# Hot-table lookup: all hot ids kept resident in SBUF, and ScalarE one-hot planes built in place

A Trainium2 kernel in raw Bass, reviewed for correctness before it was run.

## The reference

~~~python
import numpy as np
import jax
import jax.numpy as jnp
def _softmax(x, axis=-1):
    return jax.nn.softmax(x, axis=axis)
def _gelu(x):
    return jax.nn.gelu(x, approximate=True)
def _silu(x):
    return jax.nn.silu(x)
def _sigmoid(x):
    return jax.nn.sigmoid(x)
def _layernorm(x, axis=-1, eps=1e-05):
    m = jnp.mean(x, axis=axis, keepdims=True)
    v = jnp.var(x, axis=axis, keepdims=True)
    return (x - m) / jnp.sqrt(v + eps)
def _scatter_add(tgt, idx, src, axis=0):
    return tgt.at[idx].add(src)
def _segment_sum(src, seg, n):
    return jax.ops.segment_sum(src, seg, n)
kernel_name = 'mk_dlrm_tower_d1_rec_r8_a74ac0'
def setup_inputs(seed: int=0):
    np.random.seed(seed)
    _w = jnp.asarray
    def _rec_inputs():
        import jax
        import jax.numpy as jnp
        _tk = jax.random.key(seed)
        ids = jnp.stack([jax.random.randint(jax.random.fold_in(_tk, 200 + f), (512,), 0, v, jnp.int32) for f, v in enumerate([1000, 125000, 12500, 1000, 1250, 12500, 12500, 1000, 1250, 1000, 12500, 12500, 1000, 1250, 1250, 1000, 1000, 12500, 1000, 12500, 1250, 1000, 12500, 1000, 1250, 1250])], axis=1)
        tbl_0 = 0.05 * jax.random.normal(jax.random.fold_in(_tk, 500 + 0), (1000, 128), jnp.float32)
        tbl_1 = 0.05 * jax.random.normal(jax.random.fold_in(_tk, 500 + 1), (125000, 128), jnp.float32)
        tbl_2 = 0.05 * jax.random.normal(jax.random.fold_in(_tk, 500 + 2), (12500, 128), jnp.float32)
        tbl_3 = 0.05 * jax.random.normal(jax.random.fold_in(_tk, 500 + 3), (1000, 128), jnp.float32)
        tbl_4 = 0.05 * jax.random.normal(jax.random.fold_in(_tk, 500 + 4), (1250, 128), jnp.float32)
        tbl_5 = 0.05 * jax.random.normal(jax.random.fold_in(_tk, 500 + 5), (12500, 128), jnp.float32)
        tbl_6 = 0.05 * jax.random.normal(jax.random.fold_in(_tk, 500 + 6), (12500, 128), jnp.float32)
        tbl_7 = 0.05 * jax.random.normal(jax.random.fold_in(_tk, 500 + 7), (1000, 128), jnp.float32)
        tbl_8 = 0.05 * jax.random.normal(jax.random.fold_in(_tk, 500 + 8), (1250, 128), jnp.float32)
        tbl_9 = 0.05 * jax.random.normal(jax.random.fold_in(_tk, 500 + 9), (1000, 128), jnp.float32)
        tbl_10 = 0.05 * jax.random.normal(jax.random.fold_in(_tk, 500 + 10), (12500, 128), jnp.float32)
        tbl_11 = 0.05 * jax.random.normal(jax.random.fold_in(_tk, 500 + 11), (12500, 128), jnp.float32)
        tbl_12 = 0.05 * jax.random.normal(jax.random.fold_in(_tk, 500 + 12), (1000, 128), jnp.float32)
        tbl_13 = 0.05 * jax.random.normal(jax.random.fold_in(_tk, 500 + 13), (1250, 128), jnp.float32)
        tbl_14 = 0.05 * jax.random.normal(jax.random.fold_in(_tk, 500 + 14), (1250, 128), jnp.float32)
        tbl_15 = 0.05 * jax.random.normal(jax.random.fold_in(_tk, 500 + 15), (1000, 128), jnp.float32)
        tbl_16 = 0.05 * jax.random.normal(jax.random.fold_in(_tk, 500 + 16), (1000, 128), jnp.float32)
        tbl_17 = 0.05 * jax.random.normal(jax.random.fold_in(_tk, 500 + 17), (12500, 128), jnp.float32)
        tbl_18 = 0.05 * jax.random.normal(jax.random.fold_in(_tk, 500 + 18), (1000, 128), jnp.float32)
        tbl_19 = 0.05 * jax.random.normal(jax.random.fold_in(_tk, 500 + 19), (12500, 128), jnp.float32)
        tbl_20 = 0.05 * jax.random.normal(jax.random.fold_in(_tk, 500 + 20), (1250, 128), jnp.float32)
        tbl_21 = 0.05 * jax.random.normal(jax.random.fold_in(_tk, 500 + 21), (1000, 128), jnp.float32)
        tbl_22 = 0.05 * jax.random.normal(jax.random.fold_in(_tk, 500 + 22), (12500, 128), jnp.float32)
        tbl_23 = 0.05 * jax.random.normal(jax.random.fold_in(_tk, 500 + 23), (1000, 128), jnp.float32)
        tbl_24 = 0.05 * jax.random.normal(jax.random.fold_in(_tk, 500 + 24), (1250, 128), jnp.float32)
        tbl_25 = 0.05 * jax.random.normal(jax.random.fold_in(_tk, 500 + 25), (1250, 128), jnp.float32)
        _rk = jax.random.fold_in(_tk, 7)
        r_dense_x = -0.000514642 + 1.00011 * jax.random.normal(jax.random.fold_in(_rk, 101), (512, 128), jnp.float32)
        W_top1 = 0.0456912 * jax.random.normal(jax.random.fold_in(_tk, 801), (479, 512), jnp.float32)
        W_top2 = 0.0441942 * jax.random.normal(jax.random.fold_in(_tk, 802), (512, 256), jnp.float32)
        W_top3 = 0.0625 * jax.random.normal(jax.random.fold_in(_tk, 803), (256, 1), jnp.float32)
        b_top1 = jnp.zeros((512,), jnp.float32)
        b_top2 = jnp.zeros((256,), jnp.float32)
        return (r_dense_x, ids, tbl_0, tbl_1, tbl_2, tbl_3, tbl_4, tbl_5, tbl_6, tbl_7, tbl_8, tbl_9, tbl_10, tbl_11, tbl_12, tbl_13, tbl_14, tbl_15, tbl_16, tbl_17, tbl_18, tbl_19, tbl_20, tbl_21, tbl_22, tbl_23, tbl_24, tbl_25, W_top1, b_top1, W_top2, b_top2, W_top3)
    r_dense_x, ids, tbl_0, tbl_1, tbl_2, tbl_3, tbl_4, tbl_5, tbl_6, tbl_7, tbl_8, tbl_9, tbl_10, tbl_11, tbl_12, tbl_13, tbl_14, tbl_15, tbl_16, tbl_17, tbl_18, tbl_19, tbl_20, tbl_21, tbl_22, tbl_23, tbl_24, tbl_25, W_top1, b_top1, W_top2, b_top2, W_top3 = _rec_inputs()
    def _L0_rec_setup():
        import jax, jax.numpy as jnp
        import numpy as np
        F = 26
        D = 128
        B = 2048
        _TRIU_I, _TRIU_J = np.triu_indices(F + 1, k=1)
        _TRIU_I = jnp.asarray(_TRIU_I)
        _TRIU_J = jnp.asarray(_TRIU_J)
        key = jax.random.key(seed)
        k1, k2 = jax.random.split(key)
        sparse_x = jax.random.normal(k1, (B, F, D), dtype=jnp.float32)
        dense_x = jax.random.normal(k2, (B, D), dtype=jnp.float32)
        return {'sparse_x': sparse_x, 'dense_x': dense_x}
    _L0_rec_all = _L0_rec_setup()
    _L0_rec_in = {k: v for k, v in _L0_rec_all.items() if k in ()}
    del _L0_rec_all
    return {'r_dense_x': r_dense_x, 'ids': ids, 'tbl_0': tbl_0, 'tbl_1': tbl_1, 'tbl_2': tbl_2, 'tbl_3': tbl_3, 'tbl_4': tbl_4, 'tbl_5': tbl_5, 'tbl_6': tbl_6, 'tbl_7': tbl_7, 'tbl_8': tbl_8, 'tbl_9': tbl_9, 'tbl_10': tbl_10, 'tbl_11': tbl_11, 'tbl_12': tbl_12, 'tbl_13': tbl_13, 'tbl_14': tbl_14, 'tbl_15': tbl_15, 'tbl_16': tbl_16, 'tbl_17': tbl_17, 'tbl_18': tbl_18, 'tbl_19': tbl_19, 'tbl_20': tbl_20, 'tbl_21': tbl_21, 'tbl_22': tbl_22, 'tbl_23': tbl_23, 'tbl_24': tbl_24, 'tbl_25': tbl_25, 'W_top1': W_top1, 'b_top1': b_top1, 'W_top2': W_top2, 'b_top2': b_top2, 'W_top3': W_top3}
def reference(r_dense_x, ids, tbl_0, tbl_1, tbl_2, tbl_3, tbl_4, tbl_5, tbl_6, tbl_7, tbl_8, tbl_9, tbl_10, tbl_11, tbl_12, tbl_13, tbl_14, tbl_15, tbl_16, tbl_17, tbl_18, tbl_19, tbl_20, tbl_21, tbl_22, tbl_23, tbl_24, tbl_25, W_top1, b_top1, W_top2, b_top2, W_top3):
    import jax
    import jax.numpy as jnp
    def _L0_rec_ref(sparse_x, dense_x):
        import jax, jax.numpy as jnp
        import numpy as np
        F = 26
        D = 128
        B = 2048
        _TRIU_I, _TRIU_J = np.triu_indices(F + 1, k=1)
        _TRIU_I = jnp.asarray(_TRIU_I)
        _TRIU_J = jnp.asarray(_TRIU_J)
        combined = jnp.concatenate([sparse_x, dense_x[:, None, :]], axis=1)
        interact = jnp.einsum('bfd,bgd->bfg', combined, combined)
        return interact[:, _TRIU_I, _TRIU_J]
    e = jnp.stack([tbl_0[ids[:, 0]], tbl_1[ids[:, 1]], tbl_2[ids[:, 2]], tbl_3[ids[:, 3]], tbl_4[ids[:, 4]], tbl_5[ids[:, 5]], tbl_6[ids[:, 6]], tbl_7[ids[:, 7]], tbl_8[ids[:, 8]], tbl_9[ids[:, 9]], tbl_10[ids[:, 10]], tbl_11[ids[:, 11]], tbl_12[ids[:, 12]], tbl_13[ids[:, 13]], tbl_14[ids[:, 14]], tbl_15[ids[:, 15]], tbl_16[ids[:, 16]], tbl_17[ids[:, 17]], tbl_18[ids[:, 18]], tbl_19[ids[:, 19]], tbl_20[ids[:, 20]], tbl_21[ids[:, 21]], tbl_22[ids[:, 22]], tbl_23[ids[:, 23]], tbl_24[ids[:, 24]], tbl_25[ids[:, 25]]], axis=1)
    z = _L0_rec_ref(e, r_dense_x)
    z = z.reshape(z.shape[0], -1)
    h = jnp.concatenate([z, r_dense_x], axis=1)
    h = jnp.maximum(h @ W_top1 + b_top1, 0.0)
    h = jnp.maximum(h @ W_top2 + b_top2, 0.0)
    y = h @ W_top3
    return y
_drawn_inputs = setup_inputs
def setup_inputs(seed=0):
    import zlib
    import numpy as np
    out = dict(_drawn_inputs(seed))
    spreads = {'b_top1': (0.0, 0.1), 'b_top2': (0.0, 0.1)}
    factors = {}
    for name, (base, spread) in spreads.items():
        noise = np.random.default_rng([zlib.crc32(name.encode()), seed]).standard_normal(out[name].shape)
        drawn = base * np.exp(spread * noise) if base else spread * noise
        out[name] = jnp.asarray(drawn.astype(out[name].dtype))
    for name, factor in factors.items():
        out[name] = (out[name] * factor).astype(out[name].dtype)
    return out
~~~

## The kernel before

This version passed the check below.

~~~python
from contextlib import ExitStack
import concourse.bass as bass
from concourse import mybir
BATCH, DIM, TABLES = 512, 128, 26
P = 128
TILES = BATCH // P
FEATS = TABLES + 1
SUB = 32
GROUP = P // SUB
ROWS = (1000, 125000, 12500, 1000, 1250, 12500, 12500, 1000, 1250, 1000, 12500, 12500, 1000,
        1250, 1250, 1000, 1000, 12500, 1000, 12500, 1250, 1000, 12500, 1000, 1250, 1250)
HOT_ROWS = min(ROWS)
LOOKS = 8
HOT_P = HOT_ROWS // LOOKS
HOT = 8
HOT_TABLES = [f for f in range(TABLES) if ROWS[f] == HOT_ROWS][:HOT]
COLD_TABLES = [f for f in range(TABLES) if f not in HOT_TABLES]
COLD = len(COLD_TABLES)
ORDER = HOT_TABLES + COLD_TABLES + [TABLES]
BLOCK = 4
BLOCKS = -(-(COLD + 1) // BLOCK)
GRAM_ROWS = SUB * (GROUP - 1) + FEATS
ROUND = 8
ROUNDS = SUB // ROUND
REACH = TABLES // 2
WIDE = FEATS + REACH
CHUNK_F = 9
PAIR_CHUNKS = FEATS // CHUNK_F
CHUNK = CHUNK_F * REACH
TURN = CHUNK_F + REACH
K1 = PAIR_CHUNKS + 1
HID1, HID2 = 512, 256
N1, N2 = HID1 // P, HID2 // P
BUFS = 2
ACT_LOOKS = 2
DVE_LOOKS = LOOKS - ACT_LOOKS
def tower(nc, ids, hot_ids, dense, hot_tables, tables, w1, b1, w2, b2, w3, out):
    f32, f32r, i32 = mybir.dt.float32, mybir.dt.float32r, mybir.dt.int32
    ACT, ALU = mybir.ActivationFunctionType, mybir.AluOpType
    with ExitStack() as ctx:
        def sb(name, shape, dt=f32):
            return ctx.enter_context(nc.sbuf_tensor(name, shape, dt))
        def ps(name, shape):
            return ctx.enter_context(nc.psum_tensor(name, shape, f32))
        def sem(name):
            return ctx.enter_context(nc.semaphore(name))
        row_of = sb("row_of", [HOT_P, LOOKS])
        hot_ids_now = [sb(f"hot_ids_now{v}", [HOT_P, BATCH], i32) for v in range(BUFS)]
        distance = [sb(f"distance{v}", [HOT_P, ACT_LOOKS, BATCH]) for v in range(BUFS)]
        table = [sb(f"table{v}", [HOT_P, LOOKS, DIM]) for v in range(BUFS)]
        table_hi = [sb(f"table_hi{v}", [HOT_P, LOOKS, DIM], f32r) for v in range(BUFS)]
        table_lo = [sb(f"table_lo{v}", [HOT_P, LOOKS, DIM], f32r) for v in range(BUFS)]
        onehot = [sb(f"onehot{v}", [HOT_P, LOOKS, BATCH], f32r) for v in range(BUFS)]
        ids_all = sb("ids_all", [P, TILES, COLD], i32)
        emb = sb("emb", [P, TILES, COLD + 1, DIM])
        feats_t = sb("feats_t", [P, TILES, SUB, GROUP, SUB])
        dense_t = sb("dense_t", [P, 2, P])
        gram = sb("gram", [P, FEATS, SUB])
        turned = sb("turned", [P, WIDE, SUB])
        pairs = sb("pairs", [P, FEATS, REACH])
        pairs_t = sb("pairs_t", [P, PAIR_CHUNKS, P])
        h1 = sb("h1", [P, N1, P])
        h2 = sb("h2", [P, N2, P])
        y_all = sb("y_all", [P, TILES])
        w1_sb = sb("w1_sb", [P, K1, HID1])
        w2_sb = sb("w2_sb", [P, N1, HID2])
        w3_sb = sb("w3_sb", [P, N2])
        b1_sb = sb("b1_sb", [P, N1])
        b2_sb = sb("b2_sb", [P, N2])
        ident = sb("ident", [P, P])
        block_ps = [ps(f"block_ps{k}", [P, BLOCK, P]) for k in range(2)]
        gram_ps = [ps(f"gram_ps{k}", [P, ROUND, P]) for k in range(2)]
        back_ps = ps("back_ps", [P, PAIR_CHUNKS + 1, P])
        y_ps = back_ps[:, PAIR_CHUNKS, 0:1]
        mlp_ps = ps("mlp_ps", [P, N1, P])
        last_back_ps = [back_ps[:, 0, :], block_ps[0][:, 0, :], block_ps[1][:, 0, :]]
        last_h1_ps = [gram_ps[n // 2][:, (n % 2) * BLOCK, :] for n in range(N1)]
        last_h2_ps = [mlp_ps[:, 0, :], block_ps[1][:, 1, :]]
        last_y_ps = block_ps[0][:, 1, 0:1]
        look_ps = [gram_ps[0][:, 4 * v:4 * v + 4, :].rearrange("d t p -> d (t p)") for v in range(BUFS)]
        row_of_set, gram_blank = sem("row_of_set"), sem("gram_blank")
        table_in = [sem(f"table_in{v}") for v in range(BUFS)]
        hot_ids_in = [sem(f"hot_ids_in{v}") for v in range(BUFS)]
        measured = sem("measured")
        hi_ready, lo_ready = sem("hi_ready"), sem("lo_ready")
        dve_onehots, act_onehots = sem("dve_onehots"), sem("act_onehots")
        looked_up = sem("looked_up")
        emptying, looked_ready = sem("emptying"), sem("looked_ready")
        ids_in, dense_in = sem("ids_in"), sem("dense_in")
        rows_in = [[sem(f"rows_in{t}_{q}") for q in range(BLOCKS)] for t in range(TILES)]
        weights_in, biases_in = sem("weights_in"), sem("biases_in")
        ident_blank, ident_set, pads_set = sem("ident_blank"), sem("ident_set"), sem("pads_set")
        blocks_up = sem("blocks_up")
        dve_blocks, act_blocks = sem("dve_blocks"), sem("act_blocks")
        rounds_up = sem("rounds_up")
        dve_rounds, act_rounds = sem("dve_rounds"), sem("act_rounds")
        turned_ready, packed = sem("turned_ready"), sem("packed")
        back_up, pairs_ready = sem("back_up"), sem("pairs_ready")
        h1_up, h1_ready = sem("h1_up"), sem("h1_ready")
        h2_up, h2_ready = sem("h2_up"), sem("h2_ready")
        y_up, y_ready = sem("y_up"), sem("y_ready")
        last_packed = [sem(f"last_packed{c}") for c in range(PAIR_CHUNKS)]
        last_back_up = sem("last_back_up")
        last_pairs_ready = [sem(f"last_pairs_ready{c}") for c in range(PAIR_CHUNKS)]
        last_h1_up, last_h1_ready = sem("last_h1_up"), sem("last_h1_ready")
        last_h2_up = sem("last_h2_up")
        last_h2_ready = [sem(f"last_h2_ready{m}") for m in range(N2)]
        stored = sem("stored")
        DB, AB = (BLOCKS + 1) // 2, BLOCKS // 2
        DVE_DIAGONAL, ACT_DIAGONAL = range(GROUP // 2), range(GROUP // 2, GROUP)
        def places(q):
            return range(BLOCK * q, min(BLOCK * (q + 1), COLD + 1))
        def spread(q, t):
            n = len(places(q))
            return (feats_t[:, t, :, :, HOT + BLOCK * q:HOT + BLOCK * q + n].rearrange("d g s f -> d s g f"),
                    block_ps[q % 2][:, 0:n, :].rearrange("d f (s g) -> d s g f", g=SUB))
        def diagonal(r, s):
            rows = slice(SUB * s, SUB * s + FEATS)
            return (gram[rows, :, ROUND * r:ROUND * (r + 1)].rearrange("f j g -> f g j"),
                    gram_ps[r % 2][rows, :, FEATS * s:FEATS * (s + 1)])
        def pairs_of(first, last):
            f, n = CHUNK_F * first, CHUNK_F * (last - first)
            whole = turned[:, :, :]
            return (pairs[:, f:f + n, :],
                    bass.AP(whole.tensor, whole.offset + SUB + (SUB + 1) * f,
                            [list(whole.ap[0]), [SUB + 1, n], [SUB, REACH]]))
        block = ctx.enter_context(nc.Block())
        @block.sync
        def _(sp):
            def load_table(j):
                sp.dma_start(table[j % BUFS][:, :, :], hot_tables[j]).then_inc(table_in[j % BUFS], 16)
            def load_hot_ids(j):
                sp.dma_start(hot_ids_now[j % BUFS][:, :], hot_ids[j:j + 1, :].to_broadcast((HOT_P, BATCH))
                             ).then_inc(hot_ids_in[j % BUFS], 16)
            load_hot_ids(0)
            load_table(0)
            load_table(1)
            load_hot_ids(1)
            for j in range(BUFS, HOT):
                sp.wait_ge(lo_ready, j - BUFS + 1)
                load_table(j)
                sp.wait_ge(dve_onehots, DVE_LOOKS * (j - BUFS + 1))
                sp.wait_ge(measured, j - BUFS + 1)
                load_hot_ids(j)
            sp.dma_start(emb[:, :, COLD, :], dense).then_inc(dense_in, 16)
            for dst, src in ((b1_sb, b1), (b2_sb, b2)):
                sp.dma_start(dst[:], src).then_inc(biases_in, 16)
            for dst, src in ((w1_sb, w1), (w2_sb, w2), (w3_sb, w3)):
                sp.dma_start(dst[:], src).then_inc(weights_in, 16)
            sp.wait_ge(y_ready, TILES)
            sp.dma_start(out.rearrange("(p t) n -> p (t n)", t=TILES), y_all[:, :]).then_inc(stored, 16)
            sp.wait_ge(stored, 16)
        @block.gpsimd
        def _(pool):
            nc.gpsimd.iota(row_of[:, :], [[1, LOOKS]], base=0, channel_multiplier=LOOKS,
                           allow_small_or_imprecise_dtypes=True).then_inc(row_of_set, 1)
            pool.wait_ge(ident_blank, 1)
            nc.gpsimd.affine_select(out=ident[:, :], in_=ident[:, :], compare_op=ALU.not_equal, fill=1.0,
                                    base=0, pattern=[[-1, P]], channel_multiplier=1).then_inc(ident_set, 1)
            pool.wait_ge(ids_in, 16)
            for t in range(TILES):
                for n in range(COLD):
                    nc.gpsimd.indirect_dma_start(
                        emb[:, t, n, :], None, tables[n],
                        bass.IndirectOffsetOnAxis(ap=ids_all[:, t, n:n + 1], axis=0),
                    ).then_inc(rows_in[t][n // BLOCK], 16)
        @block.vector
        def _(dve):
            nc.vector.memset(ident[:, :], 0.0).then_inc(ident_blank, 1)
            nc.vector.memset(gram[:, :, :], 0.0).then_inc(gram_blank, 1)
            def pads(tiles):
                nc.vector.memset(feats_t[:, tiles, :, :, FEATS:SUB], 0.0).then_inc(pads_set, 1)
            pads(slice(0, TILES // 2))
            dve.wait_ge(row_of_set, 1)
            FIRST, REST = range(DVE_LOOKS // 2), range(DVE_LOOKS // 2, DVE_LOOKS)
            def onehots(v, n, cs):
                dve.wait_ge(hot_ids_in[v], 16 * (n + 1))
                dve.wait_ge(looked_up, BUFS * n + v + 1)
                for c in cs:
                    nc.vector.tensor_scalar(onehot[v][:, c, :], hot_ids_now[v][:, :],
                                            row_of[:, c:c + 1], None, ALU.is_equal).then_inc(dve_onehots, 1)
            def low_part(v, n):
                dve.wait_ge(looked_up, BUFS * n + v + 1)
                dve.wait_ge(hi_ready, BUFS * n + v + 1)
                nc.vector.tensor_tensor(table_lo[v][:, :, :], table[v][:, :, :],
                                        table_hi[v][:, :, :].bitcast(f32), ALU.subtract).then_inc(lo_ready, 1)
            onehots(0, 0, FIRST)
            onehots(0, 0, REST)
            low_part(0, 0)
            onehots(1, 0, FIRST)
            low_part(1, 0)
            onehots(1, 0, REST)
            with dve.Fori(1, HOT // BUFS) as i:
                for v in range(BUFS):
                    onehots(v, i, FIRST)
                    low_part(v, i)
                    onehots(v, i, REST)
            pads(slice(TILES // 2, TILES))
            def blocks(t, qs):
                for q in qs:
                    dve.wait_ge(blocks_up, BLOCKS * t + q + 1)
                    dst, src = spread(q, t)
                    last = nc.vector.tensor_copy(dst, src)
                    if COLD in places(q):
                        last = nc.vector.tensor_copy(dense_t[:, t % 2, :], block_ps[q % 2][:, COLD % BLOCK, :])
                    last.then_inc(dve_blocks, 1)
            def gram_round(t, r):
                dve.wait_ge(rounds_up, ROUNDS * t + r + 1)
                for s in DVE_DIAGONAL:
                    dst, src = diagonal(r, s)
                    last = nc.vector.tensor_copy(dst, src)
                last.then_inc(dve_rounds, 1)
            def turn_first(t):
                dve.wait_ge(act_rounds, ROUNDS * (t + 1))
                dve.wait_ge(dve_rounds, ROUNDS * (t + 1))
                nc.vector.transpose(turned[:, 1:TURN, :], gram[:, 1:TURN, :]).then_inc(turned_ready, 1)
            def turn_rest(t):
                nc.vector.transpose(turned[:, TURN:FEATS, :], gram[:, TURN:FEATS, :])
                nc.vector.transpose(turned[:, FEATS:WIDE, :], gram[:, 0:REACH, :]).then_inc(turned_ready, 1)
            def layer2(t):
                dve.wait_ge(h2_up, t + 1)
                for m in range(N2):
                    last = nc.vector.tensor_scalar(h2[:, m, :], mlp_ps[:, m, :], b2_sb[:, m:m + 1], 0.0,
                                                   ALU.add, ALU.max)
                last.then_inc(h2_ready, 1)
            def layer3(t):
                dve.wait_ge(y_up, t + 1)
                nc.vector.tensor_copy(y_all[:, t:t + 1], y_ps).then_inc(y_ready, 1)
            dve.wait_ge(biases_in, 16 * 2)
            dve.wait_ge(gram_blank, 1)
            blocks(0, range(0, BLOCKS, 2))
            for t in range(TILES):
                for r in range(ROUNDS):
                    gram_round(t, r)
                turn_first(t)
                if 0 < t < TILES - 1:
                    layer2(t - 1)
                turn_rest(t)
                if t + 1 < TILES:
                    blocks(t + 1, [0])
                    if t > 0:
                        layer3(t - 1)
                    blocks(t + 1, range(2, BLOCKS, 2))
            dve.wait_ge(turned_ready, 2 * TILES)
            dst, src = pairs_of(1, 2)
            nc.vector.tensor_copy(dst, src).then_inc(last_packed[1], 1)
            layer2(TILES - 2)
            dve.wait_ge(last_back_up, 2)
            nc.vector.tensor_copy(pairs_t[0:CHUNK, 1, :], last_back_ps[1][0:CHUNK, :]).then_inc(last_pairs_ready[1], 1)
            layer3(TILES - 2)
            dve.wait_ge(last_h2_up, 1)
            nc.vector.tensor_scalar(h2[:, 0, :], last_h2_ps[0], b2_sb[:, 0:1], 0.0,
                                    ALU.add, ALU.max).then_inc(last_h2_ready[0], 1)
            dve.wait_ge(y_up, TILES)
            nc.vector.tensor_copy(y_all[:, TILES - 1:TILES], last_y_ps).then_inc(y_ready, 1)
        @block.scalar
        def _(act):
            act.sem_inc(looked_ready, BUFS)
            def high_part(v, n):
                act.wait_ge(table_in[v], 16 * (n + 1))
                act.wait_ge(looked_up, BUFS * n + v + 1)
                nc.scalar.copy(table_hi[v][:, :, :], table[v][:, :, :]).then_inc(hi_ready, 1)
            def measure(v, n):
                act.wait_ge(hot_ids_in[v], 16 * (n + 1))
                for k in range(ACT_LOOKS):
                    c = DVE_LOOKS + k
                    last = nc.scalar.activation(distance[v][:, k, :], hot_ids_now[v][:, :], ACT.Abs,
                                                bias=row_of[:, c:c + 1], scale=-1.0)
                last.then_inc(measured, 1)
            def onehots(v, n):
                act.wait_ge(measured, BUFS * n + v + 1)
                nc.scalar.activation(onehot[v][:, DVE_LOOKS:LOOKS, :], distance[v][:, :, :], ACT.Relu,
                                     bias=1.0, scale=-1.0).then_inc(act_onehots, 1)
            def empty(v, n):
                j = BUFS * n + v
                act.wait_ge(looked_up, BUFS + j + 1)
                act.sem_inc(emptying, 1)
                dst = feats_t[:, :, :, :, bass.ds(j, 1)].rearrange("d t g s f -> d (t f) s g")
                nc.scalar.copy(dst, look_ps[v].rearrange("d (t s g) -> d t s g", t=TILES, s=GROUP)
                               ).then_inc(looked_ready, 1)
            act.dma_start(ids_all[:, :, :], ids).then_inc(ids_in, 16)
            nc.scalar.preload_act_table(ACT.Relu)
            act.wait_ge(row_of_set, 1)
            measure(0, 0)
            onehots(0, 0)
            high_part(0, 0)
            high_part(1, 0)
            measure(1, 0)
            onehots(1, 0)
            with act.Fori(1, HOT // BUFS) as i:
                for v in range(BUFS):
                    measure(v, i)
                    high_part(v, i)
                    empty(v, i - 1)
                    onehots(v, i)
            empty(0, HOT // BUFS - 1)
            def blocks(t, qs):
                for q in qs:
                    act.wait_ge(blocks_up, BLOCKS * t + q + 1)
                    dst, src = spread(q, t)
                    nc.scalar.copy(dst, src).then_inc(act_blocks, 1)
            def gram_round(t, r):
                act.wait_ge(rounds_up, ROUNDS * t + r + 1)
                if r == 0 and t > 0:
                    act.wait_ge(turned_ready, 2 * t)
                for s in ACT_DIAGONAL:
                    dst, src = diagonal(r, s)
                    last = nc.scalar.copy(dst, src)
                last.then_inc(act_rounds, 1)
            def pack(t):
                act.wait_ge(turned_ready, 2 * (t + 1))
                nc.scalar.copy(*pairs_of(0, PAIR_CHUNKS)).then_inc(packed, 1)
            def back(t):
                act.wait_ge(back_up, t + 1)
                nc.scalar.copy(pairs_t[0:CHUNK, :, :], back_ps[0:CHUNK, 0:PAIR_CHUNKS, :]
                               ).then_inc(pairs_ready, 1)
            def layer1(t):
                act.wait_ge(h1_up, t + 1)
                for n in range(N1):
                    last = nc.scalar.activation(h1[:, n, :], mlp_ps[:, n, :], ACT.Relu, bias=b1_sb[:, n:n + 1])
                last.then_inc(h1_ready, 1)
            act.wait_ge(biases_in, 16 * 2)
            act.wait_ge(gram_blank, 1)
            blocks(0, range(1, BLOCKS, 2))
            empty(1, HOT // BUFS - 1)
            for t in range(TILES):
                gram_round(t, 0)
                if t > 0:
                    layer1(t - 1)
                for r in range(1, ROUNDS):
                    gram_round(t, r)
                if t + 1 < TILES:
                    blocks(t + 1, [1])
                if t + 1 < TILES:
                    pack(t)
                    back(t)
                    blocks(t + 1, range(3, BLOCKS, 2))
            act.wait_ge(turned_ready, 2 * TILES - 1)
            nc.scalar.copy(*pairs_of(0, 1)).then_inc(last_packed[0], 1)
            act.wait_ge(turned_ready, 2 * TILES)
            nc.scalar.copy(*pairs_of(2, 3)).then_inc(last_packed[2], 1)
            for c in (0, 2):
                act.wait_ge(last_back_up, c + 1)
                nc.scalar.copy(pairs_t[0:CHUNK, c, :], last_back_ps[c][0:CHUNK, :]).then_inc(last_pairs_ready[c], 1)
            for n in range(N1):
                act.wait_ge(last_h1_up, n + 1)
                nc.scalar.activation(h1[:, n, :], last_h1_ps[n], ACT.Relu,
                                     bias=b1_sb[:, n:n + 1]).then_inc(last_h1_ready, 1)
            act.wait_ge(last_h2_up, 2)
            nc.scalar.activation(h2[:, 1, :], last_h2_ps[1], ACT.Relu, bias=b2_sb[:, 1:2]).then_inc(last_h2_ready[1], 1)
        @block.tensor
        def _(pe):
            def look_high(v, n, cs):
                j = BUFS * n + v
                for c in cs:
                    if c == 0:
                        pe.wait_ge(looked_ready, j + 1)
                        pe.wait_ge(hi_ready, j + 1)
                    if c < DVE_LOOKS:
                        pe.wait_ge(dve_onehots, DVE_LOOKS * j + c + 1)
                    elif c == DVE_LOOKS:
                        pe.wait_ge(act_onehots, j + 1)
                    nc.tensor.matmul(look_ps[v], table_hi[v][:, c, :], onehot[v][:, c, :],
                                     start=(c == 0), stop=False)
            def look_low(v, n, cs):
                for c in cs:
                    if c == 0:
                        pe.wait_ge(lo_ready, BUFS * n + v + 1)
                    last = nc.tensor.matmul(look_ps[v], table_lo[v][:, c, :], onehot[v][:, c, :],
                                            start=False, stop=(c == LOOKS - 1))
                if LOOKS - 1 in cs:
                    last.then_inc(looked_up, 1)
            FIRST, REST = range(DVE_LOOKS), range(DVE_LOOKS, LOOKS)
            def look_up(v, n):
                look_high(v, n, FIRST)
                look_low(v, n, FIRST)
                look_high(v, n, REST)
                look_low(v, n, REST)
            def blocks(t, qs):
                for q in qs:
                    pe.wait_ge(rows_in[t][q], 16 * sum(n < COLD for n in places(q)))
                    if q % 2 == 0 and DB * t + q // 2 > 0:
                        pe.wait_ge(dve_blocks, DB * t + q // 2)
                    if q % 2 == 1 and AB * t + q // 2 > 0:
                        pe.wait_ge(act_blocks, AB * t + q // 2)
                    for n in places(q):
                        last = nc.tensor.transpose(block_ps[q % 2][:, n % BLOCK, :], emb[:, t, n, :], ident[:, :])
                    last.then_inc(blocks_up, 1)
            def gram_rounds(t):
                pe.wait_ge(dve_blocks, DB * (t + 1))
                pe.wait_ge(act_blocks, AB * (t + 1))
                for r in range(ROUNDS):
                    before = ROUNDS * t + r - 2
                    if t == 0 and r == 0:
                        pe.wait_ge(looked_ready, BUFS + HOT)
                    elif before >= 0:
                        pe.wait_ge(dve_rounds, before + 1)
                        pe.wait_ge(act_rounds, before + 1)
                    for k in range(ROUND):
                        g = ROUND * r + k
                        four = feats_t[:, t, g, :, :].rearrange("d s f -> d (s f)")[:, 0:GRAM_ROWS]
                        last = nc.tensor.matmul(gram_ps[r % 2][0:GRAM_ROWS, k, 0:GROUP * FEATS], four,
                                                feats_t[:, t, g, :, 0:FEATS], start=True, stop=True)
                    last.then_inc(rounds_up, 1)
            def back(t):
                if t > 0:
                    pe.wait_ge(pairs_ready, t)
                    pe.wait_ge(y_ready, t)
                pe.wait_ge(packed, t + 1)
                for c in range(PAIR_CHUNKS):
                    last = nc.tensor.transpose(back_ps[0:CHUNK, c, :], pairs[:, CHUNK_F * c:CHUNK_F * (c + 1), :],
                                               ident[:, :])
                last.then_inc(back_up, 1)
            def layer1_dense(t):
                if t > 0:
                    pe.wait_ge(h2_ready, t)
                for n in range(N1):
                    nc.tensor.matmul(mlp_ps[:, n, :], w1_sb[:, PAIR_CHUNKS, P * n:P * (n + 1)], dense_t[:, t % 2, :],
                                     start=(n == 0), stop=False, skip_group_check=True)
            def layer1_pairs(t, ns):
                pe.wait_ge(pairs_ready, t + 1)
                for n in ns:
                    for c in range(PAIR_CHUNKS):
                        last = nc.tensor.matmul(mlp_ps[:, n, :], w1_sb[0:CHUNK, c, P * n:P * (n + 1)],
                                                pairs_t[0:CHUNK, c, :], start=False, stop=(c == PAIR_CHUNKS - 1),
                                                skip_group_check=True)
                if N1 - 1 in ns:
                    last.then_inc(h1_up, 1)
            def layer2(t):
                pe.wait_ge(h1_ready, t + 1)
                for m in range(N2):
                    for n in range(N1):
                        last = nc.tensor.matmul(mlp_ps[:, m, :], w2_sb[:, n, P * m:P * (m + 1)], h1[:, n, :],
                                                start=(n == 0), stop=(n == N1 - 1))
                last.then_inc(h2_up, 1)
            def layer3(t):
                pe.wait_ge(h2_ready, t + 1)
                for m in range(N2):
                    last = nc.tensor.matmul(y_ps, h2[:, m, :], w3_sb[:, m:m + 1],
                                            start=(m == 0), stop=(m == N2 - 1))
                last.then_inc(y_up, 1)
            pe.sem_inc(looked_up, BUFS)
            with pe.Fori(0, HOT // BUFS - 1) as i:
                for v in range(BUFS):
                    look_up(v, i)
            pe.wait_ge(ident_set, 1)
            pe.wait_ge(dense_in, 16)
            look_up(0, HOT // BUFS - 1)
            blocks(0, [0, 1])
            look_high(1, HOT // BUFS - 1, FIRST)
            look_low(1, HOT // BUFS - 1, FIRST)
            blocks(0, [2, 3])
            look_high(1, HOT // BUFS - 1, REST)
            blocks(0, range(4, BLOCKS))
            look_low(1, HOT // BUFS - 1, REST)
            pe.wait_ge(pads_set, 2)
            for t in range(TILES - 1):
                gram_rounds(t)
                if t > 0:
                    layer2(t - 1)
                blocks(t + 1, [0, 1])
                if t > 0:
                    layer3(t - 1)
                else:
                    pe.wait_ge(weights_in, 16 * 3)
                layer1_dense(t)
                blocks(t + 1, [2])
                back(t)
                blocks(t + 1, [3])
                layer1_pairs(t, range(N1 // 2))
                blocks(t + 1, range(4, BLOCKS))
                layer1_pairs(t, range(N1 // 2, N1))
            gram_rounds(TILES - 1)
            layer2(TILES - 2)
            def last_back(c):
                pe.wait_ge(last_packed[c], 1)
                nc.tensor.transpose(last_back_ps[c][0:CHUNK, :], pairs[:, CHUNK_F * c:CHUNK_F * (c + 1), :],
                                    ident[:, :]).then_inc(last_back_up, 1)
            last_back(0)
            pe.wait_ge(dve_rounds, ROUNDS * TILES)
            pe.wait_ge(act_rounds, ROUNDS * TILES)
            for n in range(N1):
                nc.tensor.matmul(last_h1_ps[n], w1_sb[:, PAIR_CHUNKS, P * n:P * (n + 1)],
                                 dense_t[:, (TILES - 1) % 2, :], start=True, stop=False)
            for c in range(1, PAIR_CHUNKS):
                last_back(c)
            def pairs_products(n, c):
                last = nc.tensor.matmul(last_h1_ps[n], w1_sb[0:CHUNK, c, P * n:P * (n + 1)], pairs_t[0:CHUNK, c, :],
                                        start=False, stop=(c == PAIR_CHUNKS - 1))
                if c == PAIR_CHUNKS - 1:
                    last.then_inc(last_h1_up, 1)
            for c in range(PAIR_CHUNKS - 1):
                pe.wait_ge(last_pairs_ready[c], 1)
                for n in range(N1):
                    pairs_products(n, c)
            pe.wait_ge(last_pairs_ready[PAIR_CHUNKS - 1], 1)
            layer3(TILES - 2)
            for n in range(N1 + 2):
                if n < N1:
                    pairs_products(n, PAIR_CHUNKS - 1)
                if n >= 2:
                    pe.wait_ge(last_h1_ready, n - 1)
                    for m in range(N2):
                        last = nc.tensor.matmul(last_h2_ps[m], w2_sb[:, n - 2, P * m:P * (m + 1)], h1[:, n - 2, :],
                                                start=(n == 2), stop=(n == N1 + 1))
                        if n == N1 + 1:
                            last.then_inc(last_h2_up, 1)
            for m in range(N2):
                pe.wait_ge(last_h2_ready[m], 1)
                last = nc.tensor.matmul(last_y_ps, h2[:, m, :], w3_sb[:, m:m + 1], start=(m == 0), stop=(m == N2 - 1))
            last.then_inc(y_up, 1)
def kernel(**inputs):
    import numpy as np
    import concourse.bacc as bacc
    from concourse.bass_utils import run_bass_kernel_spmd
    at = {}
    for i in range(FEATS):
        for j in range(i + 1, FEATS):
            at[i, j] = len(at)
    w_top1 = np.asarray(inputs["W_top1"])
    w1 = np.zeros((K1, P, HID1), w_top1.dtype)
    for f in range(FEATS):
        for delta in range(1, REACH + 1):
            i, j = sorted((ORDER[f], ORDER[(f + delta) % FEATS]))
            w1[f // CHUNK_F, (f % CHUNK_F) * REACH + delta - 1] = w_top1[at[i, j]]
    w1[PAIR_CHUNKS] = w_top1[len(at):]
    def chunks(a, n):
        return np.ascontiguousarray(np.asarray(a).reshape(n, P, -1).transpose(1, 0, 2))
    ids = np.asarray(inputs["ids"]).reshape(P, TILES, TABLES)
    arrays = {
        "ids": np.ascontiguousarray(ids[:, :, COLD_TABLES]),
        "hot_ids": np.ascontiguousarray(ids[:, :, HOT_TABLES].transpose(2, 1, 0)).reshape(HOT, BATCH),
        "dense": np.ascontiguousarray(inputs["r_dense_x"]).reshape(P, TILES, DIM),
        "w1": np.ascontiguousarray(w1.transpose(1, 0, 2)),
        "b1": chunks(inputs["b_top1"], N1).reshape(P, N1),
        "w2": chunks(inputs["W_top2"], N1),
        "b2": chunks(inputs["b_top2"], N2).reshape(P, N2),
        "w3": chunks(inputs["W_top3"], N2).reshape(P, N2),
    }
    for f in range(TABLES):
        shape = (HOT_P, LOOKS, DIM) if f in HOT_TABLES else (ROWS[f], DIM)
        arrays[f"tbl_{f}"] = np.ascontiguousarray(inputs[f"tbl_{f}"]).reshape(shape)
    nc = bacc.Bacc("TRN2", target_bir_lowering=False, num_devices=1)
    ap = {name: nc.dram_tensor(name, a.shape, mybir.dt.from_np(a.dtype), kind="ExternalInput").ap()
          for name, a in arrays.items()}
    out = nc.dram_tensor("out", (BATCH, 1), mybir.dt.float32, kind="ExternalOutput").ap()
    tower(nc, ap["ids"], ap["hot_ids"], ap["dense"], [ap[f"tbl_{f}"] for f in HOT_TABLES],
          [ap[f"tbl_{f}"] for f in COLD_TABLES], ap["w1"], ap["b1"], ap["w2"], ap["b2"], ap["w3"], out)
    return run_bass_kernel_spmd(nc, [arrays], core_ids=[0]).results[0]["out"]
~~~

## The change

The hot-table ids are no longer streamed row by row into two alternating buffers. Two broadcast DMAs load them into `hot_ids_all`, the first row alone so that work starts early and the other seven together, and the lookup loops pick row `j` with `bass.ds(j, 1)`. This drops the per-row waits from the sync queue, which then only paces the table loads. The `distance` scratch goes too: ScalarE writes the absolute distance straight into its two planes of `onehot[v]` and turns them into one-hots in place.

~~~diff
--- before.py
+++ after.py
@@ -44,10 +44,9 @@
             return ctx.enter_context(nc.psum_tensor(name, shape, f32))
         def sem(name):
             return ctx.enter_context(nc.semaphore(name))
         row_of = sb("row_of", [HOT_P, LOOKS])
-        hot_ids_now = [sb(f"hot_ids_now{v}", [HOT_P, BATCH], i32) for v in range(BUFS)]
-        distance = [sb(f"distance{v}", [HOT_P, ACT_LOOKS, BATCH]) for v in range(BUFS)]
+        hot_ids_all = sb("hot_ids_all", [HOT_P, HOT, BATCH], i32)
         table = [sb(f"table{v}", [HOT_P, LOOKS, DIM]) for v in range(BUFS)]
         table_hi = [sb(f"table_hi{v}", [HOT_P, LOOKS, DIM], f32r) for v in range(BUFS)]
         table_lo = [sb(f"table_lo{v}", [HOT_P, LOOKS, DIM], f32r) for v in range(BUFS)]
         onehot = [sb(f"onehot{v}", [HOT_P, LOOKS, BATCH], f32r) for v in range(BUFS)]
@@ -79,14 +78,14 @@
         last_y_ps = block_ps[0][:, 1, 0:1]
         look_ps = [gram_ps[0][:, 4 * v:4 * v + 4, :].rearrange("d t p -> d (t p)") for v in range(BUFS)]
         row_of_set, gram_blank = sem("row_of_set"), sem("gram_blank")
         table_in = [sem(f"table_in{v}") for v in range(BUFS)]
-        hot_ids_in = [sem(f"hot_ids_in{v}") for v in range(BUFS)]
-        measured = sem("measured")
+        first_ids_in, hot_ids_in = sem("first_ids_in"), sem("hot_ids_in")
+        measuring, measured = sem("measuring"), sem("measured")
         hi_ready, lo_ready = sem("hi_ready"), sem("lo_ready")
         dve_onehots, act_onehots = sem("dve_onehots"), sem("act_onehots")
         looked_up = sem("looked_up")
-        emptying, looked_ready = sem("emptying"), sem("looked_ready")
+        comparing, emptying, looked_ready = sem("comparing"), sem("emptying"), sem("looked_ready")
         ids_in, dense_in = sem("ids_in"), sem("dense_in")
         rows_in = [[sem(f"rows_in{t}_{q}") for q in range(BLOCKS)] for t in range(TILES)]
         weights_in, biases_in = sem("weights_in"), sem("biases_in")
         ident_blank, ident_set, pads_set = sem("ident_blank"), sem("ident_set"), sem("pads_set")
@@ -128,21 +127,20 @@
         @block.sync
         def _(sp):
             def load_table(j):
                 sp.dma_start(table[j % BUFS][:, :, :], hot_tables[j]).then_inc(table_in[j % BUFS], 16)
-            def load_hot_ids(j):
-                sp.dma_start(hot_ids_now[j % BUFS][:, :], hot_ids[j:j + 1, :].to_broadcast((HOT_P, BATCH))
-                             ).then_inc(hot_ids_in[j % BUFS], 16)
-            load_hot_ids(0)
+            def load_hot_ids(js, signal):
+                n = len(js)
+                sp.dma_start(hot_ids_all[:, js[0]:js[0] + n, :].rearrange("p j b -> p (j b)"),
+                             hot_ids[js[0]:js[0] + n, :].rearrange("j b -> (j b)").unsqueeze(0)
+                             .to_broadcast((HOT_P, n * BATCH))).then_inc(signal, 16)
+            load_hot_ids(range(0, 1), first_ids_in)
             load_table(0)
             load_table(1)
-            load_hot_ids(1)
+            load_hot_ids(range(1, HOT), hot_ids_in)
             for j in range(BUFS, HOT):
                 sp.wait_ge(lo_ready, j - BUFS + 1)
                 load_table(j)
-                sp.wait_ge(dve_onehots, DVE_LOOKS * (j - BUFS + 1))
-                sp.wait_ge(measured, j - BUFS + 1)
-                load_hot_ids(j)
             sp.dma_start(emb[:, :, COLD, :], dense).then_inc(dense_in, 16)
             for dst, src in ((b1_sb, b1), (b2_sb, b2)):
                 sp.dma_start(dst[:], src).then_inc(biases_in, 16)
             for dst, src in ((w1_sb, w1), (w2_sb, w2), (w3_sb, w3)):
@@ -173,21 +171,24 @@
             pads(slice(0, TILES // 2))
             dve.wait_ge(row_of_set, 1)
             FIRST, REST = range(DVE_LOOKS // 2), range(DVE_LOOKS // 2, DVE_LOOKS)
             def onehots(v, n, cs):
-                dve.wait_ge(hot_ids_in[v], 16 * (n + 1))
-                dve.wait_ge(looked_up, BUFS * n + v + 1)
+                j = BUFS * n + v
+                dve.wait_ge(looked_up, j + 1)
+                dve.sem_inc(comparing, 1)
                 for c in cs:
-                    nc.vector.tensor_scalar(onehot[v][:, c, :], hot_ids_now[v][:, :],
+                    nc.vector.tensor_scalar(onehot[v][:, c:c + 1, :], hot_ids_all[:, bass.ds(j, 1), :],
                                             row_of[:, c:c + 1], None, ALU.is_equal).then_inc(dve_onehots, 1)
             def low_part(v, n):
                 dve.wait_ge(looked_up, BUFS * n + v + 1)
                 dve.wait_ge(hi_ready, BUFS * n + v + 1)
                 nc.vector.tensor_tensor(table_lo[v][:, :, :], table[v][:, :, :],
                                         table_hi[v][:, :, :].bitcast(f32), ALU.subtract).then_inc(lo_ready, 1)
+            dve.wait_ge(first_ids_in, 16)
             onehots(0, 0, FIRST)
             onehots(0, 0, REST)
             low_part(0, 0)
+            dve.wait_ge(hot_ids_in, 16)
             onehots(1, 0, FIRST)
             low_part(1, 0)
             onehots(1, 0, REST)
             with dve.Fori(1, HOT // BUFS) as i:
@@ -260,17 +261,19 @@
                 act.wait_ge(table_in[v], 16 * (n + 1))
                 act.wait_ge(looked_up, BUFS * n + v + 1)
                 nc.scalar.copy(table_hi[v][:, :, :], table[v][:, :, :]).then_inc(hi_ready, 1)
             def measure(v, n):
-                act.wait_ge(hot_ids_in[v], 16 * (n + 1))
-                for k in range(ACT_LOOKS):
-                    c = DVE_LOOKS + k
-                    last = nc.scalar.activation(distance[v][:, k, :], hot_ids_now[v][:, :], ACT.Abs,
+                j = BUFS * n + v
+                act.wait_ge(looked_up, j + 1)
+                act.sem_inc(measuring, 1)
+                for c in range(DVE_LOOKS, LOOKS):
+                    last = nc.scalar.activation(onehot[v][:, c:c + 1, :], hot_ids_all[:, bass.ds(j, 1), :], ACT.Abs,
                                                 bias=row_of[:, c:c + 1], scale=-1.0)
                 last.then_inc(measured, 1)
             def onehots(v, n):
                 act.wait_ge(measured, BUFS * n + v + 1)
-                nc.scalar.activation(onehot[v][:, DVE_LOOKS:LOOKS, :], distance[v][:, :, :], ACT.Relu,
+                nc.scalar.activation(onehot[v][:, DVE_LOOKS:LOOKS, :],
+                                     onehot[v][:, DVE_LOOKS:LOOKS, :].bitcast(f32), ACT.Relu,
                                      bias=1.0, scale=-1.0).then_inc(act_onehots, 1)
             def empty(v, n):
                 j = BUFS * n + v
                 act.wait_ge(looked_up, BUFS + j + 1)
@@ -280,19 +283,21 @@
                                ).then_inc(looked_ready, 1)
             act.dma_start(ids_all[:, :, :], ids).then_inc(ids_in, 16)
             nc.scalar.preload_act_table(ACT.Relu)
             act.wait_ge(row_of_set, 1)
+            act.wait_ge(first_ids_in, 16)
             measure(0, 0)
             onehots(0, 0)
             high_part(0, 0)
             high_part(1, 0)
+            act.wait_ge(hot_ids_in, 16)
             measure(1, 0)
             onehots(1, 0)
             with act.Fori(1, HOT // BUFS) as i:
                 for v in range(BUFS):
-                    measure(v, i)
                     high_part(v, i)
                     empty(v, i - 1)
+                    measure(v, i)
                     onehots(v, i)
             empty(0, HOT // BUFS - 1)
             def blocks(t, qs):
                 for q in qs:
~~~

## The check

The check is the build for the chip, then a run in the instruction-level simulator with its race detector on. The run must end, and the outputs must be finite and agree with the reference within bounds. The ways it can end:

A. it passes
B. a data race: two accesses to the same memory (SBUF, PSUM or DRAM) that nothing orders, a PSUM bank conflict among them
C. a semaphore race: a wait that different increments can meet, or an increment or clear that is not ordered with a wait and can change what the wait sees
D. deadlock or hang: instructions wait on each other for ever, whether the build finds the cycle, the simulator stops, or the run times out
E. NaN or inf turns up in an output or on the way
F. wrong values: finite, but they differ from the reference by more than the check allows
G. a read of memory that was never written or still holds another tile's data, or an access out of bounds
H. the build refuses the kernel: no space, an operand or instruction that the hardware rules do not allow, or a check of the builder such as low-precision accumulation
I. the chip stops the program with an error

## The review, before the run

**One-hot planes 6 and 7 (greatest change).** ScalarE now writes them twice per table, first Abs and then Relu.
- The readers are the PE matmuls. For table j they wait on `act_onehots` ≥ j+1, which only the Relu raises, so the intermediate distances are never consumed.
- Overwriting must follow lookup j-2. `measure` now has `act.wait_ge(looked_up, j + 1)`. `looked_up` starts at 2 from `pe.sem_inc(looked_up, BUFS)`, so j=2 needs 3, which means lookup 0 is complete. At j=7 the value 8 means lookups 0 to 5 are complete. This is exactly sufficient.
- Abs to Relu is ordered by `act.wait_ge(measured, BUFS * n + v + 1)`. The increment sits on the second Abs only, as it did in the passing version.
- The Relu's input and output are the same bytes, element for element, so the in-place form is sound.
- VectorE's planes 0 to 5 are disjoint bytes and keep the same `looked_up` wait.

**`hot_ids_all`.**
- Two DMAs write disjoint rows, 0 and 1..7, each with its own semaphore and each issued once.
- Both VectorE and ScalarE wait `first_ids_in` ≥ 16 before row 0, and `hot_ids_in` ≥ 16 before row 1 and the loop.
- Nothing rewrites the buffer, so dropping the sync engine's `dve_onehots` and `measured` waits removes no needed ordering.

**Table loads.** `sp.wait_ge(lo_ready, j - BUFS + 1)` remains. `low_part` waits on `hi_ready`, so both readers of `table[v]` are finished before the reload. Two loads on one `table_in[v]` are never in flight together.

**Deadlock.**
- ScalarE's loop is now high part, empty, measure, one-hots. For table j, every `looked_up` wait in it asks for j+1, which is lookup j-2.
- Lookup j-2 depends only on earlier trips. PE's needs for j from ScalarE (`looked_ready`, `hi_ready`, `act_onehots`, all j+1) come from this trip with no backward edge.
- The startup order has no cycle: the sync engine issues the first four loads without waiting.
- Interleaving of lookup 7 with `blocks(0, …)` is unchanged. `looked_ready` ≥ 8 comes from the loop's last `empty`, for table 5.

**Semaphores.** `comparing` and `measuring` each have one incrementing engine and no waiter. They put an instruction between a register-valued wait and a register-addressed operand, as `emptying` already did. The net addition is two semaphores.

**Indices and shapes.**
- In the loops i is 1..3, so j = 2..7 within 8 rows.
- Operands are [125, 1, 512] on both sides.
- The source flattens n contiguous rows and broadcasts over 125 partitions. The destination's flattened row matches, at 2048 and 14336 bytes per partition.

**Space.** The old layout is about 202,860 bytes per partition. Removing 4096 + 8192 and adding 16384 gives about 206,956. The Trainium skill's SBUF page gives roughly 208 KiB usable, or 212,992 bytes, so it fits with about 6 KB spare.

**Numerics.**
- Distances are integers up to 999 now written as f32r. Zero stays zero, and rounding cannot bring an integer of 1 or more below 1, so `Relu(1 - d)` is still exactly 1 or 0.
- The last writer of the matmul operand still outputs f32r, and the `bitcast(f32)` read has a precedent in `low_part`.
- Abs and Relu were already in use here. The skill's ScalarE page describes such cheap functions as filler in every table set.

**Least trust.** The new register-addressed input on VectorE, `hot_ids_all[:, bass.ds(j, 1), :]`, deserves the least. It is used six times per table beside a pointer scalar. The pattern was previously proven only on ScalarE, as a destination in a wider dimension. Here the row range is exactly filled, so a loose builder bound on the loop variable would be refused. The `unsqueeze(0)` broadcast is also new. Neither shows a concrete fault.

Chances: A 87%, B 3%, C 1%, D 2%, E 0.5%, F 1.5%, G 1%, H 3.5%, I 0.5%.

Forecast: A

## The result

The version passed the check.

## Why

The version passed the build, the simulator and the race detector, so no fault showed at the places below. The reasons come from the code; no variant with a line left out was run.

**In-place planes of `onehot[v]`.** `measure` now writes Abs results into planes 6 and 7, which the matmuls read.
- Before the change, Abs wrote the private `distance` buffers and could run early. Now it must wait for lookup j-2, the last reader of that buffer.
- `act.wait_ge(looked_up, j + 1)` does this. `pe.sem_inc(looked_up, BUFS)` seeds 2, so j=2 asks for 3 (lookup 0 finished), and j=7 asks for 8 (lookups 0 to 5 finished).
- In the loop, `high_part(v, i)` and `empty(v, i - 1)` now stand before `measure(v, i)`. They wait on the same value, so ScalarE's program order gives the bound a second time.
- If `measure` had stayed first and had no wait of its own, Abs for table 2 could have overwritten planes that lookup 0 was still reading. That would be a data race (not run).

**Abs, Relu, matmul.** The Relu reads what the Abs wrote, on the same engine. `act.wait_ge(measured, BUFS * n + v + 1)` orders the pair. PE waits on `act_onehots`, which only the Relu increments, and the next Abs into the same buffer waits for that lookup, so PE does not see a raw distance. Moving that increment to the Abs could have let the matmul read raw distances (not run).

**Resident ids.** `hot_ids_all` is written by two DMAs to disjoint rows, each issued once with its own semaphore. Both readers wait for `first_ids_in` before row 0 and for `hot_ids_in` before row 1 and the loop. Since nothing rewrites the buffer, the sync engine's old waits on `dve_onehots` and `measured` protect nothing any more. Had both loads shared one semaphore, a wait for 16 could have been filled partly by the other load (not run).

**Table reuse.** `sp.wait_ge(lo_ready, j - BUFS + 1)` still guards the reload. `low_part` waits on `hi_ready`, so both readers of `table[v]` are done by then.

**No cycle.** For table j, every `looked_up` wait in ScalarE's loop asks for j+1, which is lookup j-2. That lookup needs nothing from the work for table j.

**Indices and space.** The loop gives j = 2..7 in eight rows. The counted layout grows by 4,096 bytes, from 202,860 to 206,956 per partition, under the roughly 208 KiB that the Trainium skill's SBUF page calls usable. The build accepted it.

**Values.** `Relu(1 - d)` is 1 for distance 0. It is 0 for any distance of 1 or more, so rounding a distance to `f32r` does no harm unless it moves 0 or brings a distance of 1 or more below 1.

The pass does not settle whether `dve.sem_inc(comparing, 1)` and `act.sem_inc(measuring, 1)` are needed. No engine waits on either. It also does not settle how much time the change saves.

## On a chip

A simulator pass leaves open how the silicon rounds distances written as `f32r`; nothing shown settles that, though the result needs only 0 to stay 0 and larger distances to stay at least 1. The kernel also relies on Abs and Relu being in the loaded table set: the Trainium skill's ScalarE page says a function missing from the active set gives wrong values without a fault, and that the compiler back end normally prevents this.

## The review in hindsight

The forecast was right. The deciding step was to take the planes that became shared and count the wait with its seed: "`looked_up` starts at 2", so "j=2 needs 3, which means lookup 0 is complete". The second was to see that only the Relu raises `act_onehots`, so the half-finished planes stay invisible to PE.

Two points could say more, though neither is an error. The review says that `comparing` and `measuring` "put an instruction between a register-valued wait and a register-addressed operand, as `emptying` already did". The placement is in the code, and the review claims no more; nothing printed shows whether this separation matters. For the ordering of Abs the review names the new wait. Under deadlock it notes the new loop order and that every `looked_up` wait asks for j+1, but it does not draw from this that `high_part` and `empty` already hold Abs back inside the loop.

Its place of least trust, the `bass.ds(j, 1)` input on VectorE, passed the check.

## What to carry to other kernels

When a private scratch buffer is folded into a buffer that another engine reads, the early writer inherits the wait that used to belong only to the later one. Count that wait with its seed for the first and last trip, and check that the consumer's semaphore is raised only by the final write. When a streamed buffer becomes resident, list what each dropped wait protected, and give a load its own semaphore where a wait is for that load alone while another is still in flight.
